# Pacing of the gather and scatter DMAs on the GpSimd queue

A Trainium2 kernel in raw Bass, reviewed for correctness before it was run.

## The reference

~~~python
import numpy as np
import jax
import jax.numpy as jnp
def _softmax(x, axis=-1):
    return jax.nn.softmax(x, axis=axis)
def _gelu(x):
    return jax.nn.gelu(x, approximate=True)
def _silu(x):
    return jax.nn.silu(x)
def _sigmoid(x):
    return jax.nn.sigmoid(x)
def _layernorm(x, axis=-1, eps=1e-05):
    m = jnp.mean(x, axis=axis, keepdims=True)
    v = jnp.var(x, axis=axis, keepdims=True)
    return (x - m) / jnp.sqrt(v + eps)
def _scatter_add(tgt, idx, src, axis=0):
    return tgt.at[idx].add(src)
def _segment_sum(src, seg, n):
    return jax.ops.segment_sum(src, seg, n)
kernel_name = 'mk_macaron_d1_jaxref_r8_708acc'
def setup_inputs(seed: int=0):
    np.random.seed(seed)
    _w = jnp.asarray
    def _L0_attn_setup():
        import jax, jax.numpy as jnp
        import numpy as np
        HIDDEN = 128
        BATCH = 4
        SEQ = 256
        def _dense(key, din, dout):
            kw, _ = jax.random.split(key)
            W = jax.random.normal(kw, (din, dout), dtype=jnp.float32) * 0.02
            b = jnp.zeros((dout,), dtype=jnp.float32)
            return (W, b)
        def _forward(x, Wg, bg, Wi, bi, A, Bp, Cp, Dp, gamma, beta, Wfg, bfg, Wfu, bfu, Wfd, bfd, Wo, bo):
            B, T, D = x.shape
            silu = jax.nn.silu
            gate = silu(x @ Wg + bg)
            u = gate * (x @ Wi + bi)
            t = jnp.arange(T, dtype=jnp.float32)[:, None]
            kernel = Bp * jnp.power(A[None, :], t)
            fft_len = 1 << int(np.ceil(np.log2(2 * T - 1)))
            Uf = jnp.fft.rfft(u, n=fft_len, axis=1)
            Kf = jnp.fft.rfft(kernel, n=fft_len, axis=0)
            y = jnp.fft.irfft(Uf * Kf[None], n=fft_len, axis=1)[:, :T, :]
            y = Cp * y + Dp * u
            mu = jnp.mean(y, axis=-1, keepdims=True)
            var = jnp.mean(jnp.square(y - mu), axis=-1, keepdims=True)
            y = (y - mu) * jax.lax.rsqrt(var + 0.001) * gamma + beta
            y = silu(y @ Wfg + bfg) * (y @ Wfu + bfu) @ Wfd + bfd
            return y @ Wo + bo
        key = jax.random.key(seed)
        ks = jax.random.split(key, 12)
        D = HIDDEN
        x = jax.random.normal(ks[0], (BATCH, SEQ, D), dtype=jnp.float32)
        Wg, bg = _dense(ks[1], D, D)
        Wi, bi = _dense(ks[2], D, D)
        A = -0.5 + 0.1 * jax.random.normal(ks[3], (D,), dtype=jnp.float32)
        Bp = 0.05 * jax.random.normal(ks[4], (D,), dtype=jnp.float32)
        Cp = 0.05 * jax.random.normal(ks[5], (D,), dtype=jnp.float32)
        Dp = jnp.zeros((D,), dtype=jnp.float32)
        gamma = jnp.ones((D,), dtype=jnp.float32)
        beta = jnp.zeros((D,), dtype=jnp.float32)
        Wfg, bfg = _dense(ks[6], D, D)
        Wfu, bfu = _dense(ks[7], D, D)
        Wfd, bfd = _dense(ks[8], D, D)
        Wo, bo = _dense(ks[9], D, D)
        return {'x': x, 'Wg': Wg, 'bg': bg, 'Wi': Wi, 'bi': bi, 'A': A, 'Bp': Bp, 'Cp': Cp, 'Dp': Dp, 'gamma': gamma, 'beta': beta, 'Wfg': Wfg, 'bfg': bfg, 'Wfu': Wfu, 'bfu': bfu, 'Wfd': Wfd, 'bfd': bfd, 'Wo': Wo, 'bo': bo}
    _L0_attn_in = _L0_attn_setup()
    def _L0_ffn_setup():
        import jax, jax.numpy as jnp
        import numpy as np
        D = 128
        H = 512
        E = 12
        K = 3
        B, S = (1, 256)
        key = jax.random.key(seed)
        ks = jax.random.split(key, 6)
        scale = 0.02
        x = jax.random.normal(ks[0], (B, S, D), dtype=jnp.float32)
        Wg = jax.random.normal(ks[1], (D, E), dtype=jnp.float32) * scale
        Wup = jax.random.normal(ks[2], (E, D, H), dtype=jnp.float32) * scale
        bup = jax.random.normal(ks[3], (E, H), dtype=jnp.float32) * scale
        Wdown = jax.random.normal(ks[4], (E, H, D), dtype=jnp.float32) * scale
        bdown = jax.random.normal(ks[5], (E, D), dtype=jnp.float32) * scale
        return {'x': x, 'Wg': Wg, 'Wup': Wup, 'bup': bup, 'Wdown': Wdown, 'bdown': bdown}
    _L0_ffn_in = _L0_ffn_setup()
    _d = {'L0_attn_x': _L0_attn_in['x'], 'L0_attn_Wg': _L0_attn_in['Wg'], 'L0_attn_bg': _L0_attn_in['bg'], 'L0_attn_Wi': _L0_attn_in['Wi'], 'L0_attn_bi': _L0_attn_in['bi'], 'L0_attn_A': _L0_attn_in['A'], 'L0_attn_Bp': _L0_attn_in['Bp'], 'L0_attn_Cp': _L0_attn_in['Cp'], 'L0_attn_Dp': _L0_attn_in['Dp'], 'L0_attn_gamma': _L0_attn_in['gamma'], 'L0_attn_beta': _L0_attn_in['beta'], 'L0_attn_Wfg': _L0_attn_in['Wfg'], 'L0_attn_bfg': _L0_attn_in['bfg'], 'L0_attn_Wfu': _L0_attn_in['Wfu'], 'L0_attn_bfu': _L0_attn_in['bfu'], 'L0_attn_Wfd': _L0_attn_in['Wfd'], 'L0_attn_bfd': _L0_attn_in['bfd'], 'L0_attn_Wo': _L0_attn_in['Wo'], 'L0_attn_bo': _L0_attn_in['bo'], 'L0_ffn_Wg': _L0_ffn_in['Wg'], 'L0_ffn_Wup': _L0_ffn_in['Wup'], 'L0_ffn_bup': _L0_ffn_in['bup'], 'L0_ffn_Wdown': _L0_ffn_in['Wdown'], 'L0_ffn_bdown': _L0_ffn_in['bdown']}
    _x0 = _d['L0_attn_x']
    _d['L0_attn_x'] = jax.random.normal(jax.random.fold_in(jax.random.key(seed), 1), (8, 512, 128), dtype=_x0.dtype)
    del _x0
    return _d
def reference(L0_attn_x, L0_attn_Wg, L0_attn_bg, L0_attn_Wi, L0_attn_bi, L0_attn_A, L0_attn_Bp, L0_attn_Cp, L0_attn_Dp, L0_attn_gamma, L0_attn_beta, L0_attn_Wfg, L0_attn_bfg, L0_attn_Wfu, L0_attn_bfu, L0_attn_Wfd, L0_attn_bfd, L0_attn_Wo, L0_attn_bo, L0_ffn_Wg, L0_ffn_Wup, L0_ffn_bup, L0_ffn_Wdown, L0_ffn_bdown):
    def _L0_attn_ref(x, Wg, bg, Wi, bi, A, Bp, Cp, Dp, gamma, beta, Wfg, bfg, Wfu, bfu, Wfd, bfd, Wo, bo):
        import jax, jax.numpy as jnp
        import numpy as np
        HIDDEN = 128
        BATCH = 4
        SEQ = 256
        def _dense(key, din, dout):
            kw, _ = jax.random.split(key)
            W = jax.random.normal(kw, (din, dout), dtype=jnp.float32) * 0.02
            b = jnp.zeros((dout,), dtype=jnp.float32)
            return (W, b)
        def _forward(x, Wg, bg, Wi, bi, A, Bp, Cp, Dp, gamma, beta, Wfg, bfg, Wfu, bfu, Wfd, bfd, Wo, bo):
            B, T, D = x.shape
            silu = jax.nn.silu
            gate = silu(x @ Wg + bg)
            u = gate * (x @ Wi + bi)
            t = jnp.arange(T, dtype=jnp.float32)[:, None]
            kernel = Bp * jnp.power(A[None, :], t)
            fft_len = 1 << int(np.ceil(np.log2(2 * T - 1)))
            Uf = jnp.fft.rfft(u, n=fft_len, axis=1)
            Kf = jnp.fft.rfft(kernel, n=fft_len, axis=0)
            y = jnp.fft.irfft(Uf * Kf[None], n=fft_len, axis=1)[:, :T, :]
            y = Cp * y + Dp * u
            mu = jnp.mean(y, axis=-1, keepdims=True)
            var = jnp.mean(jnp.square(y - mu), axis=-1, keepdims=True)
            y = (y - mu) * jax.lax.rsqrt(var + 0.001) * gamma + beta
            y = silu(y @ Wfg + bfg) * (y @ Wfu + bfu) @ Wfd + bfd
            return y @ Wo + bo
        return _forward(x, Wg, bg, Wi, bi, A, Bp, Cp, Dp, gamma, beta, Wfg, bfg, Wfu, bfu, Wfd, bfd, Wo, bo)
    def _L0_ffn_ref(x, Wg, Wup, bup, Wdown, bdown):
        import jax, jax.numpy as jnp
        import numpy as np
        D = 128
        H = 512
        E = 12
        K = 3
        B, S = (1, 256)
        gate_logits = jnp.einsum('bsd,de->bse', x, Wg)
        topw, sel = jax.lax.top_k(gate_logits, K)
        topw = jax.nn.softmax(topw.astype(jnp.float32), axis=-1).astype(x.dtype)
        cw = jnp.einsum('bsk,bske->bse', topw, jax.nn.one_hot(sel, E, dtype=x.dtype))
        h = jax.nn.gelu(jnp.einsum('bsd,edh->ebsh', x, Wup) + bup[:, None, None, :], approximate=False)
        y = jnp.einsum('ebsh,ehd->ebsd', h, Wdown) + bdown[:, None, None, :]
        return jnp.einsum('bse,ebsd->bsd', cw, y)
    x = L0_attn_x
    x = x + 0.5 * _L0_ffn_ref(_layernorm(x, axis=-1), L0_ffn_Wg, L0_ffn_Wup, L0_ffn_bup, L0_ffn_Wdown, L0_ffn_bdown)
    x = x + _L0_attn_ref(_layernorm(x, axis=-1), L0_attn_Wg, L0_attn_bg, L0_attn_Wi, L0_attn_bi, L0_attn_A, L0_attn_Bp, L0_attn_Cp, L0_attn_Dp, L0_attn_gamma, L0_attn_beta, L0_attn_Wfg, L0_attn_bfg, L0_attn_Wfu, L0_attn_bfu, L0_attn_Wfd, L0_attn_bfd, L0_attn_Wo, L0_attn_bo)
    x = x + 0.5 * _L0_ffn_ref(_layernorm(x, axis=-1), L0_ffn_Wg, L0_ffn_Wup, L0_ffn_bup, L0_ffn_Wdown, L0_ffn_bdown)
    return x
_drawn_inputs = setup_inputs
def setup_inputs(seed=0):
    import zlib
    import numpy as np
    out = dict(_drawn_inputs(seed))
    spreads = {'L0_attn_bg': (0.0, 0.1),
     'L0_attn_bi': (0.0, 0.1),
     'L0_attn_Dp': (0.0, 0.1),
     'L0_attn_gamma': (1.0, 0.2),
     'L0_attn_beta': (0.0, 0.1),
     'L0_attn_bfg': (0.0, 0.1),
     'L0_attn_bfu': (0.0, 0.1),
     'L0_attn_bfd': (0.0, 0.1),
     'L0_attn_bo': (0.0, 0.1)}
    factors = {}
    for name, (base, spread) in spreads.items():
        noise = np.random.default_rng([zlib.crc32(name.encode()), seed]).standard_normal(out[name].shape)
        drawn = base * np.exp(spread * noise) if base else spread * noise
        out[name] = jnp.asarray(drawn.astype(out[name].dtype))
    for name, factor in factors.items():
        out[name] = (out[name] * factor).astype(out[name].dtype)
    return out
~~~

## The kernel before

This version passed the check below.

Parts that the change does not touch are left out, as marked.

~~~python
from contextlib import ExitStack
import concourse.bass as bass
from concourse import mybir
F32 = mybir.dt.float32
BF16 = mybir.dt.bfloat16
F16 = mybir.dt.float16
U32 = mybir.dt.uint32
I32 = mybir.dt.int32
ALU = mybir.AluOpType
ACT = mybir.ActivationFunctionType
AX = mybir.AxisListType
P = 128
D = 128
HID = 512
C = HID // P
E = 12
EX = E + 1
K = 3
T = 4096
NH = 2
NT = T // P // NH
NQ = NT // 4
NTL = (K * NT * P + E * (P - 1)) // P
NG = (NTL + 3) // 4
GA = -((E * (P - 1) - K * NT * P * 3 // 4) // P) // 4
NA = 4 * GA
CAP = NT * P + P
ROWS = E * CAP + P
DX = (D, D + 4)
OUTSIDE = 1.0e5
NW = 6
NXL = 3
NYS = 6
NROW = 7
LAG = 3
NHB = 3
NHT = 5
BANK = NHB + 2
NSIDE = 8 - BANK
RSQRT_SEED = float(0x5F3759DF)
R2, R1, R0 = 0.375145406, -3.335914569, 5.001549558
COUNTS = "worked out on the chip from counts of at most a half's tokens"
NPH = 4
TILES = [(n, n % 2, k) for n in range(NPH) for k in range(NTL)]
NI = len(TILES)
def size(g):
    return min(4, NTL - 4 * g)
FIRST = [("P", "WC", 0), ("PA", "TF", 0), ("PA", "TF", 1), ("P", "L", 0), ("PA", "TF", 2), ("P", "L", 1), ("PA", "TF", 3),
         ("P", "L", 2), ("P", "L", 3), ("PA", "B", 0), ("P", "KB", 0), ("A", "N", 0), ("A", "N", 1), ("A", "N", 2),
         ("A", "N", 3), ("A", "TO", 0), ("A", "TO", 1), ("A", "TO", 2), ("A", "TO", 3), ("A", "Z", 0), ("P", "I", 0)]
BIAS = [("V", "B3", 3), ("PA", "W0", 3), ("PAV", "W1", 5), ("S", "W1", 7)]
ROUTE = [("V", "N", -1), ("V", "N'", -1), ("A", "N", 2), ("PA", "T", 3), ("PV", "L", 4), ("PV", "K", 6)]
ROUTE_AT = (1, 14, 18, 22)
AHEAD = 4 * NXL
SCATTERED = tuple(max(0, (3 * (k - 10)) // 5) for k in range(NTL - AHEAD))
CHAIN = [
# ... lines 57 to 80 left out
TABLES_A = [("V", "A0", 0), ("V", "A1", 1), ("V", "A2", 2)]
TABLES_B = [("V", "Z0", 0), ("A", "Z", 1), ("V", "Z1", 1), ("V", "Z2", 2), ("V", "Z3", 3), ("V", "Y0", 4), ("V", "Y1", 5),
            ("V", "Y2", 6), ("V", "Y3", 7)]
TABLES_AT = ((34, 38), (47, 63), (51, 64))
FETCHED = tuple(min(K * NT, 6 + (13 * k) // 25) for k in range(NTL))
FINAL_AT = tuple(next((k + 8 for k in range(NTL - 8) if FETCHED[k] >= K * (t + 1)), NTL) for t in range(NT))
LATE = tuple(t for t in range(NT) if FINAL_AT[t] == NTL)
# ... lines 88 to 119 left out
SLOTS = schedule()
RING = {"WC": 1, "B": 1, "T": 1, "L": 1, "K": 1, "KB": 1, "I": 1, "A1": 1, "A2": 2, "A3": 1, "A4": 1, "A5": 2, "A7": 1, "W0": 1, "W1": 1}
READ = {("A2", 1): 2, ("A3", 0): 3.5, ("A5", 1): 2}
# ... lines 123 to 178 left out
USED, LAST = ring()
# ... lines 180 to 186 left out
def macaron_kernel(nc, a, out):
    with ExitStack() as ctx:
        def sb(name, shape, dt=F32):
            return ctx.enter_context(nc.sbuf_tensor(name, shape, dt))
        def sem(name):
            return ctx.enter_context(nc.semaphore(name))
        psum = [ctx.enter_context(nc.psum_tensor(f"ps{i}", [P, 512], F32)) for i in range(8)]
        HB, YB = psum[0:NHB], psum[NHB:NHB + 2]
        xs = [nc.dram_tensor(f"xs{h}", [ROWS, DX[h]], F32, kind="Internal").ap() for h in range(NH)]
        xn0 = nc.dram_tensor("xn0", [1 + NT * P, D], F32, kind="Internal").ap()
        ys = [nc.dram_tensor(f"ys{h}", [NTL * P, D], F32, kind="Internal").ap() for h in range(NH)]
        yk = nc.dram_tensor("yk", [K * NT * P, D], F32, kind="Internal").ap()
        WU = [sb(f"WU{i}", [P, HID]) for i in range(NW)]
        WD = sb("WD", [P, E, HID])
        BU = sb("BU", [P, E * C])
        BD = sb("BD", [P, E * D])
        X = sb("X", [P, NH * NT, D])
        XN = [sb(f"XN{h}", [P, NT, DX[h]]) for h in range(NH)]
# ... lines 205 to 210 left out
        LT = sb("LT", [P, P], BF16)
        ones = sb("ones", [P, P], BF16)
        ioei, ioe = sb("ioei", [P, EX], I32), sb("ioe", [P, EX])
        capi, cap = sb("capi", [P, EX], I32), sb("cap", [P, EX])
        ioci, ioc = sb("ioci", [P, NT], I32), sb("ioc", [P, NT])
        iotli, iotl = sb("iotli", [P, NTL], I32), sb("iotl", [P, NTL])
        toki, ytki = sb("toki", [P, NT], I32), sb("ytki", [P, NT], I32)
        iopi, iop = sb("iopi", [P, P], I32), sb("iop", [P, P], F16)
        iotpi, iotp = sb("iotpi", [P, NTL], I32), sb("iotp", [P, NTL], F16)
        tok = sb("tok", [P, NT])
        st16, mv16 = sb("st16", [P, NT, 6]), sb("mv16", [P, NT, 2])
        v16, nr16, na16, nb16 = (sb(n, [P, NT]) for n in ("v16", "nr16", "na16", "nb16"))
        IX16, WHO16 = sb("IX16", [P, NT, 8], U32), sb("WHO16", [P, NT, K])
        OH16, M16a, M16 = sb("OH16", [P, NT, K, E], BF16), sb("M16a", [P, NT, E], BF16), sb("M16", [P, E, NT], BF16)
        run, MC16 = sb("run", [P, E, NT], BF16), sb("MC16", [P, E, NT], BF16)
        SL16, tk16, PS16 = sb("SL16", [P, NT, E]), sb("tk16", [P, NT, K, E]), sb("PS16", [P, NT, K])
        PI, PM = sb("PI", [P, NT, K], I32), sb("PM", [P, NT, K], I32)
        PF, TF = sb("PF", [P, NT, K]), sb("TF", [P, NT, K])
        SG = sb("SG", [P, NTL], U32)
        ge0, EFf, ei0 = sb("ge0", [1, 4, E]), sb("EFf", [1, 4]), sb("ei0", [1, 4])
        eF = sb("eF", [1, 4], U32)
        EFp, eip = sb("EFp", [1, NTL]), sb("eip", [1, NTL])
        gl = sb("gl", [P, 1])
        one = sb("one", [P, EX])
        pad = sb("pad", [P, DX[1]])
        bur = sb("bur", [E * C, P])
        bor = [sb(f"bor{i}", [1, D]) for i in range(3)]
        bob = [sb(f"bob{i}", [1, D], BF16) for i in range(3)]
        BO3 = sb("BO3", [3, D], BF16)
        wfdT, wfo = sb("wfdT", [P, D]), sb("wfo", [P, D])
        sT, tg, ag = ([sb(f"{n}{c}", [P, 512]) for c in range(NQ)] for n in ("sT", "tg", "ag"))
        st6 = [sb(f"st6{c}", [P, 4, 6]) for c in range(NQ)]
        mv = [sb(f"mv{c}", [P, 4, 2]) for c in range(NQ)]
        v1, na, nb = ([sb(f"{n}{c}", [P, 4]) for c in range(NQ)] for n in ("v1", "na", "nb"))
        nr4 = sb("nr4", [P, NT])
        nr = [nr4[:, 4 * c:4 * c + 4] for c in range(NQ)]
        IX = [sb(f"IX{c}", [P, 4, 8], U32) for c in range(NQ)]
        OH4 = sb("OH4", [P, NQ, K, 4, E], BF16)
        OH = [OH4[:, c] for c in range(NQ)]
        M = [sb(f"M{c}", [P, E, 4], BF16) for c in range(NQ)]
        run4, MC = sb("run4", [P, E, 4], BF16), [sb(f"MC{c}", [P, E, 4], BF16) for c in range(NQ)]
        SLF4, SLD4, SLT4, SLH4 = (sb(n, [P, NQ, K, 4]) for n in ("SLF4", "SLD4", "SLT4", "SLH4"))
        tk4 = sb("tk4", [P, NQ, K, 4, E], BF16)
        SY = [sb(f"SY{h}", [P, NQ, K, 4], U32) for h in range(NH)]
        M01, SL2, tk = sb("M01", [P, 4, E]), sb("SL2", [P, 4, E]), sb("tk", [P, K, 4, E])
        V = [sb(f"V{h}", [P, NT, 8]) for h in range(NH)]
        dV, eV = sb("dV", [P, NT, K]), sb("eV", [P, NT, K])
        sV, rV = sb("sV", [P, NT]), sb("rV", [P, NT])
        WK = [sb(f"WK{h}", [P, NT, K]) for h in range(NH)]
        SX = [sb(f"SX{h}", [P, K, NT], U32) for h in range(NH)]
        RC = [sb(f"RC{h}", [P, 2, E]) for h in range(NH)]
        cnt, nte, end, base, dlt = (sb(n, [P, EX]) for n in ("cnt", "nte", "end", "base", "dlt"))
        nfa, enda, basa, dlta, don, rem = (sb(n, [P, EX]) for n in ("nfa", "enda", "basa", "dlta", "don", "rem"))
        gt, ge, stp = sb("gt", [P, E, NT]), sb("ge", [P, NTL, E]), sb("stp", [P, E])
        lay, thr, hop = (sb(n, [P, E], BF16) for n in ("lay", "thr", "hop"))
        capt, basc = sb("capt", [P, E]), sb("basc", [P, E])
        ei, RF, RR = sb("ei", [P, NTL]), sb("RF", [1, NTL]), sb("RR", [1, NTL])
        EF = [sb(f"EF{n}", [P, NTL]) for n in range(NPH)]
        eB, eD, eW, eR = ([sb(f"{x}{n}", [1, NTL], U32) for n in range(NPH)] for x in ("eB", "eD", "eW", "eR"))
        eP = [sb(f"eP{n}", [1, E], U32) for n in range(NPH)]
        xl = [sb(f"xl{i}", [P, 4, DX[1]]) for i in range(NXL)]
        xT = [sb(f"xT{i}", [P, 512]) for i in range(2)]
        hT = [sb(f"hT{i}", [P, HID]) for i in range(NHT)]
        Ys = [sb(f"Ys{i}", [P, 4, D]) for i in range(NYS)]
        eq, dk = sb("eq", [P, 4, 2]), sb("dk", [P, 4])
        row = [sb(f"row{i}", [P, 4], U32) for i in range(NROW)]
        YG = sb("YG", [P, NT, K, D])
        breath = sb("breath", [P, 256])
        YL = WD[:, :, :].rearrange("p e n -> p (e n)").rearrange("p (t k d) -> p t k d", k=K, d=D)
        hot = YG[:, :, :, :].rearrange("p t k d -> p (t k d)").bitcast(F16)
        PO = hot[:, 0:NT * K * P].rearrange("p (t k r) -> p t k r", k=K, r=P)
        TO = hot[:, NT * K * P:NT * K * (P + NTL)].rearrange("p (t k i) -> p t k i", k=K, i=NTL)
        TE = hot[:, NT * K * (P + NTL):NT * K * (P + 2 * NTL)].rearrange("p (t k i) -> p t k i", k=K, i=NTL)
        s_x = [sem(f"s_x{i}") for i in range(NH * NQ)]
        s_wg, s_v, s_bur, s_bor, s_b3, s_wdn, s_bd = (sem(n) for n in (
            "s_wg", "s_v", "s_bur", "s_bor", "s_b3", "s_wdn", "s_bd"))
        s_dv, s_pool = sem("s_dv"), sem("s_pool")
        s_iota, s_id, s_lt, s_cst, s_bp, s_ac, s_but, s_bu, s_wcp = (sem(n) for n in (
            "s_iota", "s_id", "s_lt", "s_cst", "s_bp", "s_ac", "s_but", "s_bu", "s_wcp"))
        s_xn, s_tp, s_te, s_lg, s_m, s_ct, s_sx, s_taba, s_tab, s_dV, s_eV, s_sy, s_ep = (sem(n) for n in (
            "s_xn", "s_tp", "s_te", "s_lg", "s_m", "s_ct", "s_sx", "s_taba", "s_tab", "s_dV", "s_eV", "s_sy", "s_ep"))
        s_l0, s_wc, s_xn0, s_m0, s_ct0, s_sl0, s_end, s_tab0, s_tf, s_oh, s_ot, s_to, s_inv, s_sg = (sem(n) for n in (
            "s_l0", "s_wc", "s_xn0", "s_m0", "s_ct0", "s_sl0", "s_end", "s_tab0", "s_tf", "s_oh", "s_ot", "s_to", "s_inv",
            "s_sg"))
        s_x0, s_x1 = ([sem(f"{n}{j}") for j in range(4)] for n in ("s_x0", "s_x1"))
        s_xp0, s_xh0 = sem("s_xp0"), sem("s_xh0")
        s_xg = [sem(f"s_xg{i}") for i in range(NXL)]
        s_sc = [[sem(f"s_sc{h}{x}") for x in "ab"] for h in range(NH)]
        s_pad = [sem(f"s_pad{h}") for h in range(NH)]
        s_w = [sem(f"s_w{i}") for i in range(NW)]
        s_xl = [sem(f"s_xl{i}") for i in range(NXL)]
        s_xp, s_xh, s_row, s_up, s_h, s_dn, s_Y = (sem(n) for n in (
            "s_xp", "s_xh", "s_row", "s_up", "s_h", "s_dn", "s_Y"))
        s_ys, s_yk = ([sem(f"{n}{i}") for i in range(NYS)] for n in ("s_ys", "s_yk"))
        s_yg = [sem(f"s_yg{t}") for t in range(NT)]
        s_cb = [sem(f"s_cb{q}") for q in range(NQ)]
        s_l1, s_l2, s_n1, s_t1, s_e1, s_g2, s_i2, s_a2, s_c1, s_du, s_c2, s_t3, s_l3, s_n3 = (sem(n) for n in (
            "s_l1", "s_l2", "s_n1", "s_t1", "s_e1", "s_g2", "s_i2", "s_a2", "s_c1", "s_du", "s_c2", "s_t3", "s_l3", "s_n3"))
        s_t4, s_e4, s_g5, s_i5, s_a5, s_u5, s_wp, s_wt, s_wo, s_wb, s_p7, s_X = (sem(n) for n in (
            "s_t4", "s_e4", "s_g5", "s_i5", "s_a5", "s_u5", "s_wp", "s_wt", "s_wo", "s_wb", "s_p7", "s_X"))
        s_fin, s_out, s_fs, s_fp, s_fe = (sem(n) for n in ("s_fin", "s_out", "s_fs", "s_fp", "s_fe"))
        s_fy = [sem(f"s_fy{q}") for q in range(NQ)]
        xv = a["x"].rearrange("b s d -> (b s) d").rearrange("(t p) d -> p t d", p=P)
        ov = out.rearrange("b s d -> (b s) d").rearrange("(t p) d -> p t d", p=P)
        wup = a["ffn_Wup"].rearrange("e p n -> (e p) n")
        WDf = WD[:, :, :].rearrange("p e n -> p (e n)")
        def drained(use):
            (kind, h, q, p), u = use
            r, c = 4 * (2 * p + h) + q + 1, 4 * h + q + 1
            return {"T": (s_te, r), "L": (s_m, r), "K": (s_sx, r - NQ), "KB": (s_sl0, 1), "I": (s_sg, 1), "A1": (s_e1, c), "A2": ((s_a2, c), (s_c1, 2 * c - 1))[u % 2],
                    "A3": (s_n3, c), "A4": (s_e4, c), "A5": ((s_a5, s_u5)[u % 2], c), "A7": (s_X, c), "W0": (s_wt, 1), "W1": (s_wb, 2),
                    "X": ((s_xh0, single(h // NG, 4 * (h % NG) + q) + 1) if 4 * (h % NG) < singles(h // NG) else
                          (s_xh, h - h // NG - 1)), "B": (s_bu, 1), "WC": (s_wc, 2)}[kind]
        def landed(m):
            if m < NG:
                return s_xg[m % NXL], 16 * sum(size(x) for x in range(m % NXL, m + 1, NXL) if x > 1)
            return s_xl[m % NXL], 16 * sum(size(x % NG) for x in range(NG, m + 1) if x % NXL == m % NXL and x % NG)
        def first_landed(n, x):
            return (s_x1[x], 16 * n) if n else (s_x0[x], 16) if x < 4 else (s_yk[x - 4], 16)
        def turned(n, x):
            m, j = NG * n + x // 4, x % 4
            return (s_xp0, single(n, x) // 4 * 3 + j + 1) if j < 3 else (s_xp, m + 1)
        def tables_of(n, g):
            return (s_tab0, 1) if n == 0 else (s_taba, n) if g < GA else (s_tab, n)
        def scattered(h, q, n):
            return s_sc[h][q // 3], 16 * 4 * K * ((n + 1) // 2) * (1 if q == 3 else 3)
        def stored(m):
            if m < 3 * NG:
                return s_ys[m % NYS], 16 * sum(2 if x % NG == NG - 1 else 1 for x in range(m % NYS, m + 1, NYS))
            return s_yk[m % NYS], 16 * ((m % NYS < 4) + sum(size(x % NG) for x in range(3 * NG, m + 1) if x % NYS == m % NYS))
        def table(e, t, g, top):
            return nc.values_load_multi_w_load_instructions(
                t[0:1, 4 * g:4 * g + size(g)], engines=(e.engine,), min_val=0, max_val=top,
                skip_runtime_bounds_check_because=COUNTS)[1]
        block = ctx.enter_context(nc.Block())
        @block.sync
        def _(e):
            w_at, pad_at = {}, {}
            def load_x(q):
                e.dma_start(X[:, 4 * q:4 * q + 4, :], xv[:, 4 * q:4 * q + 4, :]).then_inc(s_x[q], 16)
            e.dma_start(wgate[:], a["ffn_Wg"]).then_inc(s_wg, 16)
            load_x(0)
            load_x(2)
            e.dma_start(bur[:], a["ffn_bup"].rearrange("e (c d) -> (e c) d", d=P)).then_inc(s_bur, 16)
            e.dma_start(bor[0][:], a["attn_bo"].rearrange("(o d) -> o d", o=1)).then_inc(s_bor, 16)
            for q in range(NQ):
                e.wait_ge(s_x[q], 16)
            for x in range(E):
                e.dma_start(WD[:, x, :].rearrange("p (c d) -> p c d", d=D),
                            a["ffn_Wdown"][x].rearrange("(c p) d -> p c d", p=P)).then_inc(s_wdn, 16)
            e.dma_start(BD[:], a["ffn_bdown"].rearrange("(o e) d -> o (e d)", o=1).to_broadcast([P, E * D])
                        ).then_inc(s_bd, 16)
            e.wait_ge(s_cst, 1)
            e.dma_start(xn0[0:1, :], pad[0:1, 0:D]).then_inc(s_xn0, 16)
            for h in range(NH):
                e.dma_start(xs[h][E * CAP:ROWS, :], pad[:, 0:DX[h]]).then_inc(s_pad[h], 16)
            for q in range(NQ):
                e.wait_ge(s_xn, q + 1)
                e.dma_start(xn0[1:1 + NT * P, :].rearrange("(t p) d -> p t d", p=P)[:, 4 * q:4 * q + 4, :],
                            XN[0][:, 4 * q:4 * q + 4, 0:D]).then_inc(s_xn0, 16)
            def load_w(i):
                n, h, k = TILES[i]
                if i == 0:
                    e.wait_ge(s_tf, 1)
                    for j, v in enumerate(table(e, eF, 0, D * (E - 1))):
                        w_at[j] = v
                elif k % 4 == 0:
                    e.wait_ge(*tables_of(n, k // 4))
                    for j, v in enumerate(table(e, eD[n], k // 4, D * (E - 1))):
                        w_at[j] = v
                if i >= NW:
                    e.wait_ge(s_up, i - NW + 1)
                e.dma_start(WU[i % NW][:], wup[bass.ds(w_at[k % 4], P), :]).then_inc(s_w[i % NW], 16)
            def load_rows(m):
                n, g = m // NG, m % NG
                h = n % 2
                e.wait_ge(*tables_of(n, g))
                at = table(e, eR[n], g, ROWS - P)
                if g == 0:
                    e.wait_ge(*scattered(h, 0, n))
                if g == GA:
                    e.wait_ge(*scattered(h, NQ - 1, n))
                    e.wait_ge(s_pad[h], 16 * (1 + E * ((n + 1) // 2)))
                if m >= NXL:
                    e.wait_ge(s_xp, m - NXL + 1)
                if m >= 3 * NG + NXL:
                    e.wait_ge(s_row, g - NXL + 1)
                for j in range(size(g)):
                    e.dma_start(xl[m % NXL][:, j, 0:DX[h]], xs[h][bass.ds(at[j], P), :]
                                ).then_inc(s_xl[m % NXL] if g else s_x1[j], 16)
            def pads(h, x, p):
                n = 2 * p + h
                if x % 2 == 0:
                    e.wait_ge(s_ep, n)
                    _, at = nc.values_load_multi_w_load_instructions(
# ... lines 406 to 417 left out
            def store_y(m):
                n, g = m // NG, m % NG
                if n == 2 and g == 0:
                    for t in range(NT):
                        e.wait_ge(s_yg[t], 16 * K)
                e.wait_ge(s_Y, NTL * n + 4 * g + size(g))
                e.dma_start(ys[n % 2].rearrange("(j p) d -> p j d", p=P)[:, 4 * g:4 * g + size(g), :],
                            Ys[m % NYS][:, 0:size(g), :]).then_inc(s_ys[m % NYS], 16)
            def store(g, a=0, b=4):
                e.dma_start(ov[:, 4 * g + a:4 * g + b, :], X[:, 4 * g + a:4 * g + b, :]).then_inc(s_out, 16)
# ... lines 428 to 456 left out
            e.wait_ge(s_dn, NI)
            for m in range(4 * NG - NYS, 4 * NG):
                e.wait_ge(*stored(m))
            for q in range(NQ):
                src = yk.rearrange("(p t k) d -> p t k d", t=NT, k=K)
                e.dma_start(YL[:, 4 * q:4 * q + 4, :, :], src[:, 4 * q:4 * q + 4, :, :]).then_inc(s_fy[q], 16)
            e.wait_ge(s_fin, 3)
            store(2)
            e.wait_ge(s_fe, 1)
            store(4)
            e.wait_ge(s_fin, 4)
            store(5)
            e.wait_ge(s_fe, 2)
            store(6)
            e.wait_ge(s_fin, 5)
            store(7)
            e.wait_ge(s_fin, 6)
            store(3, 0, 3)
            e.wait_ge(s_fin, 7)
            store(3, 3, 4)
            e.wait_ge(s_out, 16 * (NH * NQ + 1))
        @block.gpsimd
        def _(e):
            po = Tick(s_pool)
            po.on(e.memset(ident[:], 0.0))
            e.wait_ge(s_pool, po.n)
            e.affine_select(out=ident[:], in_=ident[:], compare_op=ALU.not_equal, fill=1.0, base=0, pattern=[[-1, P]],
                            channel_multiplier=1).then_inc(s_id, 1)
            e.iota(ioei[:], [[1, EX]], base=0, channel_multiplier=0)
            e.iota(capi[:], [[CAP, EX]], base=0, channel_multiplier=0)
            e.iota(ioci[:], [[P, NT]], base=0, channel_multiplier=0)
            e.iota(iotli[:], [[1, NTL]], base=0, channel_multiplier=0)
            e.iota(iotpi[:], [[P, NTL]], base=0, channel_multiplier=0)
            e.iota(iopi[:], [[1, P]], base=0, channel_multiplier=0)
            e.iota(ytki[:], [[K, NT]], base=0, channel_multiplier=K * NT)
            e.iota(toki[:], [[P, NT]], base=0, channel_multiplier=1).then_inc(s_iota, 1)
            po.on(e.memset(LT[:], 1.0))
            e.wait_ge(s_pool, po.n)
            po.on(e.affine_select(out=LT[:], in_=LT[:], compare_op=ALU.is_gt, fill=0.0, base=0, pattern=[[1, P]],
                                  channel_multiplier=-1))
            e.wait_ge(s_pool, po.n)
            e.memset(ones[:], 1.0).then_inc(s_lt, 1)
            e.wait_ge(s_iota, 1)
            e.wait_ge(s_end, 1)
            po.on(e.tensor_tensor(
                ge0[:], iotl[0:1, 0:4].rearrange("p (i o) -> p i o", o=1).to_broadcast([1, 4, E]),
                end[0:1, 0:E].rearrange("p (o e) -> p o e", o=1).to_broadcast([1, 4, E]), ALU.subtract))
            e.wait_ge(s_pool, po.n)
            po.on(e.tensor_scalar(ge0[:], ge0[:], 1.0, 0.0, ALU.add, ALU.max))
            e.wait_ge(s_pool, po.n)
            po.on(e.tensor_scalar(ge0[:], ge0[:], 1.0, None, ALU.min))
            e.wait_ge(s_pool, po.n)
            po.on(e.tensor_tensor(ge0[:, :, 0:6], ge0[:, :, 0:6], ge0[:, :, 6:12], ALU.add))
            e.wait_ge(s_pool, po.n)
            po.on(e.tensor_tensor(ge0[:, :, 0:3], ge0[:, :, 0:3], ge0[:, :, 3:6], ALU.add))
            e.wait_ge(s_pool, po.n)
            po.on(e.tensor_tensor(EFf[:], ge0[:, :, 0], ge0[:, :, 1], ALU.add))
            e.wait_ge(s_pool, po.n)
            po.on(e.tensor_tensor(EFf[:], EFf[:], ge0[:, :, 2], ALU.add))
            e.wait_ge(s_pool, po.n)
            po.on(e.tensor_scalar(ei0[:], EFf[:], float(E - 1), None, ALU.min))
            e.wait_ge(s_pool, po.n)
            e.tensor_scalar(eF[:], ei0[:], float(D), None, ALU.mult).then_inc(s_tf, 1)
            x_top, row_top, y_top, k_top = (e.to_reg(n) for n in (NT * P, E * CAP - 1, NTL * P - 1, K * NT * P - 1))
            def pause():
                e.wait_ge(s_pool, po.n)
                po.on(e.memset(breath[:], 0.0))
            def gather_x(k):
                m = k // 4
                if m >= NXL:
                    e.wait_ge(s_xp, m - NXL + 1)
                e.indirect_dma_start(
                    xl[m % NXL][:, k % 4, 0:D], None, xn0, bass.IndirectOffsetOnAxis(SG[:, k:k + 1], 0),
                    bounds_check=x_top, oob_is_err=False).then_inc(s_x0[k] if k < 4 else s_yk[k - 4] if k < 8 else s_xg[m % NXL], 16)
            def scatter_x(h, q, p, x):
                r = 4 * (2 * p + h) + q + 1
                t, k = 4 * q + x // K, x % K
                if x == 0:
                    e.wait_ge(s_xn, r)
                    e.wait_ge(s_sx, r - NQ)
                    if p and h:
                        e.wait_ge(s_xp, NG * (h + 1))
                e.indirect_dma_start(
                    xs[h], bass.IndirectOffsetOnAxis(SX[h][:, k, t:t + 1], 0), XN[h][:, t, :], None,
                    bounds_check=row_top, oob_is_err=False).then_inc(s_sc[h][q // 3], 16)
            def gather_y(n, t, k):
                h, q = n % 2, t // 4
                if t == 0 and k == 0:
                    e.wait_ge(s_sy, n + 1)
                    for m in range(NG * (n + 1) - NYS, NG * (n + 1)):
                        e.wait_ge(*stored(m))
                if n and t % 4 == 0 and k == 0:
                    e.wait_ge(s_cb[q], n)
                e.indirect_dma_start(
                    YG[:, t, k, :], None, ys[h], bass.IndirectOffsetOnAxis(SY[h][:, q, k, t % 4:t % 4 + 1], 0),
                    bounds_check=y_top, oob_is_err=False).then_inc(s_yg[t], 16)
            def scatter_y(i):
                n, h, k = TILES[i]
                g = k // 4
                e.wait_ge(s_Y, i + 1)
                e.wait_ge(s_row, g + 1)
                e.indirect_dma_start(
                    yk, bass.IndirectOffsetOnAxis(row[g % NROW][:, k % 4:k % 4 + 1], 0),
                    Ys[(3 * NG + g) % NYS][:, k % 4, :], None,
                    bounds_check=k_top, oob_is_err=False).then_inc(s_yk[(3 * NG + g) % NYS], 16)
            e.wait_ge(s_xn0, 16 * (NQ + 1))
            e.wait_ge(s_sg, 1)
            for k in range(AHEAD):
                gather_x(k)
                pause()
            done = 0
            for k in range(NTL - AHEAD):
                gather_x(k + AHEAD)
                pause()
                while done < SCATTERED[k]:
                    scatter_x(1, done // (4 * K), 0, done % (4 * K))
                    pause()
                    done += 1
            while done < K * NT:
                scatter_x(1, done // (4 * K), 0, done % (4 * K))
                pause()
                done += 1
            for i in range(NTL, NI):
                for kind, h, q, p in SLOTS["G"][i]:
                    if kind == "K":
                        for x in range(4 * K):
                            scatter_x(h, q, p, x)
                            pause()
                    elif kind == "Y":
                        for t in range(4 * q, 4 * q + 4):
                            for k in range(K):
                                gather_y(h, t, k)
                                pause()
            got = 0
            for x in range(NTL):
                while got < FETCHED[x]:
                    gather_y(2, got // K, got % K)
                    got += 1
                scatter_y(3 * NTL + x)
            while got < K * NT:
                gather_y(2, got // K, got % K)
                got += 1
        @block.tensor
        def _(e):
            wd_at = {}
            def bank(step, u=0):
                b, before = USED[step][u]
                if before:
                    e.wait_ge(*drained(before))
                return psum[b]
            def turn4(ps, src):
                for j in range(4):
                    i = e.transpose(ps[:, j * P:(j + 1) * P], src[j], ident[:])
                return i
            def side(step):
                kind, h, q, p = step
                r, c = 4 * (2 * p + h) + q + 1, 4 * h + q + 1
                xrq = [XN[h][:, 4 * q + j, 0:D] for j in range(4)]
                if kind == "T":
                    e.wait_ge(*((s_X, c) if p else (s_x[4 * h + q], 16)))
                    turn4(bank(step), [X[:, NT * h + 4 * q + j, :] for j in range(4)]).then_inc(s_tp, 1)
                elif kind == "TF":
                    e.wait_ge(s_x[q], 16)
                    turn4(psum[q], [X[:, 4 * q + j, :] for j in range(4)]).then_inc(s_tp, 1)
                elif kind == "WC":
                    e.wait_ge(s_wg, 16)
                    e.wait_ge(s_wc, 1)
                    e.matmul(bank(step)[:, 0:E], avg[:], wgate[:], start=True, stop=True).then_inc(s_wcp, 1)
                elif kind == "B":
                    e.wait_ge(s_bur, 16)
                    e.transpose(bank(step)[:, 0:E * C], bur[:], ident[0:E * C, 0:E * C]).then_inc(s_but, 1)
                elif kind == "L":
                    e.wait_ge(s_te, r)
                    e.wait_ge(s_wc, 2)
                    lg = bank(step)
                    for j in range(4):
                        i = e.matmul(lg[:, j * E:(j + 1) * E], sT[q][:, j * P:(j + 1) * P], wgc[:], start=True, stop=True)
                    i.then_inc(s_lg, 1)
                elif kind == "KB":
                    e.wait_ge(s_m0, 1)
                    ct = bank(step)
                    e.matmul(ct[:, 0:NT * E].rearrange("p (t e) -> p t e", e=E), LT[:], M16[:, :, :].rearrange("p e t -> p t e"),
                             start=True, stop=True)
                    e.matmul(ct[:, E:NT * E].rearrange("p (t e) -> p t e", e=E), ones[:],
                             MC16[:, :, 0:NT - 1].rearrange("p e t -> p t e"), start=False, stop=True, skip_group_check=True)
                    e.matmul(ct[:, NT * E:(NT + 1) * E], ones[:], MC16[:, :, NT - 1], start=True, stop=True,
                             skip_group_check=True).then_inc(s_ct0, 1)
                elif kind == "I":
                    inv = bank(step)
                    for t in range(NT):
                        e.wait_ge(s_oh, t + 1)
                        e.wait_ge(s_to, t + 1)
                        for k in range(K):
                            i = e.matmul(inv[:, 0:NTL], PO[:, t, k, :], TO[:, t, k, :], start=(t == 0 and k == 0),
                                         stop=(t == NT - 1 and k == K - 1))
                    i.then_inc(s_inv, 1)
                elif kind == "K":
# ... lines 654 to 687 left out
                elif kind == "A7":
                    e.wait_ge(s_u5, c)
                    e.wait_ge(s_wb, 2)
                    e.wait_ge(s_b3, 48)
                    po = bank(step)
                    e.matmul(po[:, :].rearrange("p (t d) -> p t d", d=D), ones[0:3, :],
                             BO3[:, :].rearrange("p (o d) -> p o d", o=1).to_broadcast([3, 4, D]), start=True, stop=True)
                    for j in range(4):
                        i = e.matmul(po[:, j * P:(j + 1) * P], tg[q][:, j * P:(j + 1) * P], wfo[:],
                                     start=False, stop=True, skip_group_check=True)
                    i.then_inc(s_p7, 1)
            def turn_x(m):
# ... lines 700 to 702 left out
                for j in range(size(g)):
                    i = e.transpose(ps[:, j * P:(j + 1) * P], xl[m % NXL][:, j, 0:D], ident[:])
                i.then_inc(s_xp, 1)
                e.wait_ge(*tables_of(n, g))
                for j, v in enumerate(table(e, eW[n], g, HID * (E - 1))):
                    wd_at[(m, j)] = v
            def turn_first(n, x):
                m, j = NG * n + x // 4, x % 4
                ps = bank(("X", m, j, 0))
                e.wait_ge(*(first_landed(n, x)))
                e.transpose(ps[:, 0:P], xl[m % NXL][:, j, 0:D], ident[:]).then_inc(s_xp0 if j < 3 else s_xp, 1)
                if j == 0:
                    e.wait_ge(*tables_of(n, 0))
# ... lines 716 to 774 left out
        def _(e):
# ... lines 776 to 889 left out
            for i in range(NI):
# ... lines 891 to 898 left out
                if 2 <= k < 4 and n:
# ... lines 900 to 902 left out
                    e.dma_start(ys[(n - 1) % 2].rearrange("(j p) d -> p j d", p=P)[:, 4 * (NG - 1) + a:4 * (NG - 1) + b, :],
                                Ys[m % NYS][:, a:b, :]).then_inc(s_ys[m % NYS], 16)
                if next_group(i) is not None:
                    turn_x(next_group(i))
# ... lines 907 to 921 left out
        def _(e):
# ... lines 923 to 950 left out
            def combine(n, t):
                h, q = n % 2, t // 4
                x = X[:, NT * h + t, :]
                e.wait_ge(s_yg[t], 16 * K * (n + 1))
                for k in range(K):
                    i = e.scalar_tensor_tensor(x, YG[:, t, k, :], WK[h][:, t, k:k + 1], x, ALU.mult, ALU.add)
# ... lines 957 to 962 left out
            def combine2(h, t):
                q = t // 4
                for j in (t, t + 1):
                    e.wait_ge(s_yg[j], 16 * K * (h + 1))
                for k in range(K):
                    for j in (t, t + 1):
# ... lines 969 to 1341 left out
            def turn_x(m):
# ... lines 1343 to 1345 left out
                if n == 3:
# ... lines 1347 to 1351 left out
                    dv.on(e.tensor_tensor(
                        eq[:, 0:k, :], xl[m % NXL][:, 0:k, D + 1:D + K],
                        EF[n][:, 4 * g:4 * g + k].rearrange("p (j o) -> p j o", o=1).to_broadcast([P, k, 2]), ALU.is_equal))
                    e.wait_ge(s_dv, dv.n)
                    dv.on(e.scalar_tensor_tensor(dk[:, 0:k], eq[:, 0:k, 1], 2.0, eq[:, 0:k, 0], ALU.mult, ALU.add))
                    e.wait_ge(s_dv, dv.n)
                    if g >= NROW:
                        e.wait_ge(*stored(m - NROW))
                    e.tensor_tensor(row[g % NROW][:, 0:k], dk[:, 0:k], xl[m % NXL][:, 0:k, DX[1] - 1], ALU.add
                                    ).then_inc(s_row, 1)
                for j, v in enumerate(table(e, eD[n], g, D * (E - 1))):
                    bd_at[(m, j)] = v
            def bias_down(i):
                n, h, k = TILES[i]
                e.wait_ge(s_dn, pair_end(pair(i)))
                m = NG * n + k // 4
                if k % 4 == 0 and m >= NYS:
                    e.wait_ge(*stored(m - NYS))
                e.tensor_tensor(Ys[m % NYS][:, k % 4, :], YB[pair(i) % 2][:, k % 2 * D:k % 2 * D + D], BD[:, bass.ds(bd_at.pop((m, k % 4)), D)],
                                ALU.add).then_inc(s_Y, 1)
            e.memset(avg[:], 1.0 / P).then_inc(s_wc, 1)
# ... lines 1373 to 1427 left out
_ATTN = ["Wg", "bg", "Wi", "bi", "A", "Bp", "Cp", "Dp", "gamma", "beta", "Wfg", "bfg", "Wfu", "bfu", "Wfd", "bfd",
         "Wo", "bo"]
_INS = ["L0_attn_x"] + [f"L0_attn_{n}" for n in _ATTN] + [f"L0_ffn_{n}" for n in ("Wg", "Wup", "bup", "Wdown", "bdown")]
def kernel(**inputs):
# ... lines 1432 to 1437 left out
    for name in _INS:
# ... lines 1439 to 1441 left out
        args[key] = nc.dram_tensor(f"in_{name}_dram", x.shape, _mybir.dt.from_np(x.dtype), kind="ExternalInput").ap()
    out = nc.dram_tensor("out_0_dram", (8, 512, 128), _mybir.dt.float32, kind="ExternalOutput").ap()
# ... lines 1444 to 1447 left out
~~~

## The change

GpSimd issues long runs of indirect DMAs: token gathers, row scatters, result gathers and result scatters. Until now it spaced most of them with a dummy `memset` of `breath`. The change drops that buffer and `pause()`. Each DMA instead waits until the one two or four places before it has landed, so the queue's depth is bounded by real completions. Three new helpers, `fetched`, `put_down` and `sent`, turn a DMA's position into the semaphore and count that mark its arrival.

~~~diff
--- before.py
+++ after.py
@@ -274,9 +274,8 @@
         Ys = [sb(f"Ys{i}", [P, 4, D]) for i in range(NYS)]
         eq, dk = sb("eq", [P, 4, 2]), sb("dk", [P, 4])
         row = [sb(f"row{i}", [P, 4], U32) for i in range(NROW)]
         YG = sb("YG", [P, NT, K, D])
-        breath = sb("breath", [P, 256])
         YL = WD[:, :, :].rearrange("p e n -> p (e n)").rearrange("p (t k d) -> p t k d", k=K, d=D)
         hot = YG[:, :, :, :].rearrange("p t k d -> p (t k d)").bitcast(F16)
         PO = hot[:, 0:NT * K * P].rearrange("p (t k r) -> p t k r", k=K, r=P)
         TO = hot[:, NT * K * P:NT * K * (P + NTL)].rearrange("p (t k i) -> p t k i", k=K, i=NTL)
@@ -337,8 +336,18 @@
         def stored(m):
             if m < 3 * NG:
                 return s_ys[m % NYS], 16 * sum(2 if x % NG == NG - 1 else 1 for x in range(m % NYS, m + 1, NYS))
             return s_yk[m % NYS], 16 * ((m % NYS < 4) + sum(size(x % NG) for x in range(3 * NG, m + 1) if x % NYS == m % NYS))
+        def fetched(k):
+            m = k // 4
+            if k < 8:
+                return (s_x0[k], 16) if k < 4 else (s_yk[k - 4], 16)
+            return s_xg[m % NXL], 16 * (4 * sum(1 for x in range(m % NXL, m, NXL) if x > 1) + k % 4 + 1)
+        def put_down(h, q, p, x):
+            return s_sc[h][q // 3], 16 * (4 * K * ((1 if q == 3 else 3) * p + q % 3) + x + 1)
+        def sent(k):
+            m = 3 * NG + k // 4
+            return s_yk[m % NYS], 16 * ((m % NYS < 4) + 4 * sum(1 for x in range(3 * NG, m) if x % NYS == m % NYS) + k % 4 + 1)
         def table(e, t, g, top):
             return nc.values_load_multi_w_load_instructions(
                 t[0:1, 4 * g:4 * g + size(g)], engines=(e.engine,), min_val=0, max_val=top,
                 skip_runtime_bounds_check_because=COUNTS)[1]
@@ -517,13 +526,13 @@
             po.on(e.tensor_scalar(ei0[:], EFf[:], float(E - 1), None, ALU.min))
             e.wait_ge(s_pool, po.n)
             e.tensor_scalar(eF[:], ei0[:], float(D), None, ALU.mult).then_inc(s_tf, 1)
             x_top, row_top, y_top, k_top = (e.to_reg(n) for n in (NT * P, E * CAP - 1, NTL * P - 1, K * NT * P - 1))
-            def pause():
-                e.wait_ge(s_pool, po.n)
-                po.on(e.memset(breath[:], 0.0))
             def gather_x(k):
                 m = k // 4
+                back = 4 if k < AHEAD else 2
+                if k >= back:
+                    e.wait_ge(*fetched(k - back))
                 if m >= NXL:
                     e.wait_ge(s_xp, m - NXL + 1)
                 e.indirect_dma_start(
                     xl[m % NXL][:, k % 4, 0:D], None, xn0, bass.IndirectOffsetOnAxis(SG[:, k:k + 1], 0),
@@ -535,8 +544,11 @@
                     e.wait_ge(s_xn, r)
                     e.wait_ge(s_sx, r - NQ)
                     if p and h:
                         e.wait_ge(s_xp, NG * (h + 1))
+                back = 4 if p else 2
+                if 12 * (q % 3) + x >= back:
+                    e.wait_ge(*put_down(h, q, p, x - back))
                 e.indirect_dma_start(
                     xs[h], bass.IndirectOffsetOnAxis(SX[h][:, k, t:t + 1], 0), XN[h][:, t, :], None,
                     bounds_check=row_top, oob_is_err=False).then_inc(s_sc[h][q // 3], 16)
             def gather_y(n, t, k):
@@ -546,48 +558,47 @@
                     for m in range(NG * (n + 1) - NYS, NG * (n + 1)):
                         e.wait_ge(*stored(m))
                 if n and t % 4 == 0 and k == 0:
                     e.wait_ge(s_cb[q], n)
+                j = K * t + k - (4 if n < 2 else 2)
+                if j >= 0:
+                    e.wait_ge(s_yg[j // K], 16 * (K * n + j % K + 1))
                 e.indirect_dma_start(
                     YG[:, t, k, :], None, ys[h], bass.IndirectOffsetOnAxis(SY[h][:, q, k, t % 4:t % 4 + 1], 0),
                     bounds_check=y_top, oob_is_err=False).then_inc(s_yg[t], 16)
             def scatter_y(i):
                 n, h, k = TILES[i]
                 g = k // 4
                 e.wait_ge(s_Y, i + 1)
                 e.wait_ge(s_row, g + 1)
+                if k >= 2:
+                    e.wait_ge(*sent(k - 2))
                 e.indirect_dma_start(
                     yk, bass.IndirectOffsetOnAxis(row[g % NROW][:, k % 4:k % 4 + 1], 0),
                     Ys[(3 * NG + g) % NYS][:, k % 4, :], None,
                     bounds_check=k_top, oob_is_err=False).then_inc(s_yk[(3 * NG + g) % NYS], 16)
             e.wait_ge(s_xn0, 16 * (NQ + 1))
             e.wait_ge(s_sg, 1)
             for k in range(AHEAD):
                 gather_x(k)
-                pause()
             done = 0
             for k in range(NTL - AHEAD):
                 gather_x(k + AHEAD)
-                pause()
                 while done < SCATTERED[k]:
                     scatter_x(1, done // (4 * K), 0, done % (4 * K))
-                    pause()
                     done += 1
             while done < K * NT:
                 scatter_x(1, done // (4 * K), 0, done % (4 * K))
-                pause()
                 done += 1
             for i in range(NTL, NI):
                 for kind, h, q, p in SLOTS["G"][i]:
                     if kind == "K":
                         for x in range(4 * K):
                             scatter_x(h, q, p, x)
-                            pause()
                     elif kind == "Y":
                         for t in range(4 * q, 4 * q + 4):
                             for k in range(K):
                                 gather_y(h, t, k)
-                                pause()
             got = 0
             for x in range(NTL):
                 while got < FETCHED[x]:
                     gather_y(2, got // K, got % K)
~~~

## The check

The check is the build for the chip, then a run in the instruction-level simulator with its race detector on. The run must end, and the outputs must be finite and agree with the reference within bounds. The ways it can end:

A. it passes
B. a data race: two accesses to the same memory (SBUF, PSUM or DRAM) that nothing orders, a PSUM bank conflict among them
C. a semaphore race: a wait that different increments can meet, or an increment or clear that is not ordered with a wait and can change what the wait sees
D. deadlock or hang: instructions wait on each other for ever, whether the build finds the cycle, the simulator stops, or the run times out
E. NaN or inf turns up in an output or on the way
F. wrong values: finite, but they differ from the reference by more than the check allows
G. a read of memory that was never written or still holds another tile's data, or an access out of bounds
H. the build refuses the kernel: no space, an operand or instruction that the hardware rules do not allow, or a check of the builder such as low-precision accumulation
I. the chip stops the program with an error

## The review, before the run

Constants: NT=16, NQ=4, NTL=59, NG=15, AHEAD=12, NXL=3, NYS=6. Only GpSimd's issue order and waits change; no data access moves.

**Removal of `breath`.** Nothing in the code shown reads it. `po.n` is not used after the `ge0` chain, and SBUF use shrinks. Safe.

**`fetched`, the counts.** Tiles 0..7 have a semaphore each (`s_x0[k]`, `s_yk[k-4]`). Groups 2 and later use `s_xg[m % NXL]`, and `if x > 1` skips groups 0 and 1. The totals match `gather_x`'s increments, so every wait can be reached.

**`fetched`, what can meet the wait.** For k=4..11 the wait is on tile k-4, which has its own semaphore: clean.
- At k=12, `back` is 2 and the wait is `s_xg[2] >= 48`, meant for tile 10.
- Tiles 8, 9, 10 and 11 are all in flight on `s_xg[2]`, because the waits so far covered only tiles 0..7. Their total is 64.
- Tiles 8, 9 and 11, or a mix of partial increments, reach 48 without tile 10.
- At k=14 the wait is `s_xg[0] >= 16` with tiles 12 and 13 both outstanding.

The Trainium skill's page "DMA: Bandwidth & Descriptors" says that an intermediate value does not identify which DMA landed, and that one queue does not order completions. These waits guard no data, but a detector that checks whether a wait has one possible set of increments should object here, early in the run.

The older code avoids this shape in every place shown. It has a semaphore per first tile (borrowing `s_yk` for tiles 4..7), `s_sc` split into "a" and "b", one `s_fy[q]` per load, and full totals in `landed`, `stored` and `scattered`.

**`sent` and `gather_y`.** The counts are right: `sent` includes the one borrowed gather through `(m % NYS < 4)`, and `s_yg` uses `K * n + j % K + 1`. Both are again partial counts with neighbours in flight. `sent(k - 2)` can be met by tile k-1 of the same group. In `gather_y`, for n < 2, `j % K == 0` leaves two later DMAs on the same `s_yg[t]`.

**`put_down`, the counts.** It adds `(1 if q == 3 else 3) * p` earlier rounds for either half.
- For h=1 that holds: p=0 is scattered in the first phase and p=1 later.
- For h=0 there is no p=0 scatter. The first phase reads `xn0` through `gather_x`, and the opening loop calls only `scatter_x(1, ..., 0, ...)`.
- `scattered(0, 0, 2)` confirms it: 16·12·1·3 = 576, a single round. `s_sx` is also offset by `r - NQ`.
- At h=0, p=1, q=0, x=4 the wait is `s_sc[0][0] >= 16*(36+0+1) = 592`. Four DMAs have been issued, so the semaphore is at most 64, and the whole round ends at 576.

GpSimd would stop there for ever. `load_rows` for n=2 would never see 576, and the other engines would stall behind it. This is a certain hang if the run gets that far.

**Which comes first.** The ambiguous wait at `gather_x(12)` comes in phase 0. The impossible wait comes in the slots from `i = NTL` on. A detector that reports as it runs meets the former first. The hang is first only if DMAs of one queue are taken to complete in order, or if races are reported only at the end.

**Other hazards.** The buffer-reuse waits on `s_xp`, `s_cb`, `s_Y` and `s_row` are untouched, so no new data race is apparent. Shapes, dtypes and numerics do not change.

Least trust: the partial-count waits on semaphores shared by DMAs in flight, starting with `e.wait_ge(*fetched(k - back))`; then `put_down` for h=0.

A 2%, B 3%, C 56%, D 36%, E 0%, F 1%, G 1%, H 1%, I 0%

Forecast: C.

## The result

The version failed with a semaphore race.

~~~text
SemaphoreRace: Pool (I-3986) waits for semaphore $165 s_xg2 >= 48, which can be met by Pool (I-3978) (incremented it to 16), Pool (I-3980) (incremented it to 32), Pool (I-3982) (incremented it to 48) and also by Pool (I-3980) (incremented it to 32), Pool (I-3982) (incremented it to 48), Pool (I-3984) (incremented it to 64): on hardware the wait may pass after either.
~~~

## Why

**The fault.** In `gather_x` the change adds `e.wait_ge(*fetched(k - back))`, with `back = 4 if k < AHEAD else 2`. `fetched` gives tiles 0 to 7 a semaphore each. From tile 8 on, the tiles of a group share `s_xg[m % NXL]`, and, unless the tile waited for is the last of its group, the wait is for a count part-way through that group. Such a count says how many increments have arrived, not which DMA has landed.

**The arithmetic.**
- Group m=2 is tiles 8, 9, 10 and 11. They are the first users of `s_xg[2]`, which they raise to 16, 32, 48 and 64 in issue order. These are I-3978, I-3980, I-3982 and I-3984 in the message.
- For k=4 to 11, `back` is 4, so the waits name tiles 0 to 7. No wait yet covers a tile of group 2.
- The opening loop ends at k=11. The next DMA is `gather_x(12)`, where `back` is 2. `fetched(10)` gives m=2, an empty sum and `k % 4 + 1` = 3, so the wait is `s_xg[2] >= 48`.
- All four gathers of group 2 may be in flight. Any three completions reach 48. The message names 8, 9, 10 and, as the other choice, 9, 10, 11.
- No other Pool wait asks for 48 on `s_xg[2]`: `fetched` yields it only for tile 10, and `landed(2)` is 64. So I-3986 belongs to trip k=12.

**The same shape elsewhere (not run).**
- `gather_x(14)` waits for `s_xg[0] >= 16` with tiles 12 and 13 both out.
- `scatter_x(1, 0, 0, 2)` waits for 16 on `s_sc[1][0]` with two scatters out.
- `gather_y` at n=0, t=1, k=1 waits for 16 on `s_yg[0]` with three gathers out.
- `scatter_y` at k=2 waits for `sent(0)` = 32 on `s_yk[3]` with two scatters out.

**What has nothing to do with it.** Deleting `breath` and its `memset` frees space and orders no data in the code shown. The waits on `s_xp`, `s_cb`, `s_Y` and `s_row` are unchanged.

**Repair.** None is shown. The change undone is the version before, with `pause()`, which passed. One repair that keeps completion pacing is to wait only for totals that need every increment issued so far on that semaphore (not run). In `gather_x`, for k of 12 and above with `k % 4 == 0`, that is `e.wait_ge(*landed(k // 4 - 1))`. At k=12 this asks `s_xg[2]` for 64, which only all four gathers can supply, and the semaphore's next user, tile 20, is issued after the wait. This makes the wait's meaning exact and does not merely silence the check. The other three functions need the same, at the end of each tile's three gathers, each run of twelve scatters and each group. One semaphore per DMA in flight, as tiles 0 to 7 have, would also leave each wait a single meaning (not run for the others).

**A second fault (not run).** `put_down` counts `(1 if q == 3 else 3) * p` earlier rounds for both halves. `scattered(0, 0, 2)` is 576, one round. With h=0, p=1, q=0, x=4 the wait is 16·37 = 592, after four scatters worth at most 64. That wait could never be met, and the repair must count rounds for h=0 differently. The slot lists that supply p are left out, so p=1 is inferred from `s_sx, r - NQ`.

**Not settled.** The evidence does not show whether the removed pauses can be dropped with no pacing at all, nor how deep the queue may safely get.

## On a chip

The early pass itself should corrupt nothing in the code shown: the wait at k=12 only paces the queue, and reuse of `xl` is held by `e.wait_ge(s_xp, m - NXL + 1)`; this rests on the code, with the readers of group 2 partly left out. The Trainium skill's page "DMA: Bandwidth & Descriptors" says that a wait shared by DMAs in flight can pass before the intended one has landed, so the intended bound on outstanding DMAs would not hold exactly. The separate `put_down` count for h=0, if reached as inferred, would hang a chip too (not run).

## The review in hindsight

The review was right and named the very wait: "At k=12, `back` is 2 and the wait is `s_xg[2] >= 48`, meant for tile 10."

The deciding step was to list what was in flight on that semaphore at that trip, "because the waits so far covered only tiles 0..7", and not to stop once the totals were seen to be reachable. It then compared this with the older code's habit of full totals or one semaphore per tile.

It illustrated the ambiguity with tiles 8, 9 and 11, while the message names 9, 10 and 11. Both follow from any three of four reaching 48.

It also found the `put_down` count of 592 against 576 and set the two faults in code order, which favoured the race. The run is consistent with that order and says nothing about the hang.

One remark is broader than the code. `sent(k - 2)` is ambiguous at most trips but not at `k % 4 == 1`, where it names the last tile of the previous group and so a full total.

## What to carry to other kernels

When a change adds waits on DMA semaphores, list for each wait every DMA that may be in flight on that semaphore at that trip. If the count is above what earlier waits have already established and below the total of all increments issued on that semaphore so far, and the DMAs left out were issued without a wait for the counted ones, different sets can meet it; the race detector refused such a wait here although it only paces a queue. Look for full totals, or a semaphore for each DMA in flight, and check that the semaphore's next user cannot be issued before the wait has passed, or before its issuer has waited for the counted increments; issue order on one queue does not order completions.
